# A change to a kernel

A Trainium2 kernel in raw Bass. Each change is traced through the code before it is run; then its result is given, and at the end why.

## The inputs

From the reference program:

~~~python
kernel_name = 'mk_conv_seq_d2_conv_nhwc192_r4_908793'
~~~

The reference program's inputs, by name, type and shape:

~~~text
x: float32 [32, 56, 56, 48]
L0_conv_W1: float32 [16, 48]
L0_conv_b1: float32 [16]
L0_conv_W2: float32 [16, 16]
L0_conv_b2: float32 [16]
L0_conv_mask_token: float32 [8, 16]
L0_conv_Wh: float32 [2304, 16]
L0_conv_bh: float32 [2304]
L0_conv_Wd: float32 [16, 48]
L0_conv_bd: float32 [16]
L0_conv_Wu: float32 [48, 16]
L0_conv_bu: float32 [48]
L1_conv_ln1_g: float32 [48]
L1_conv_ln1_b: float32 [48]
L1_conv_w_qkv: float32 [48, 144]
L1_conv_b_qkv: float32 [144]
L1_conv_bias_table: float32 [169, 6]
L1_conv_w_proj: float32 [48, 48]
L1_conv_b_proj: float32 [48]
L1_conv_ln2_g: float32 [48]
L1_conv_ln2_b: float32 [48]
L1_conv_w_ffn1: float32 [3, 3, 48, 192]
L1_conv_bn1_scale: float32 [192]
L1_conv_bn1_shift: float32 [192]
L1_conv_w_ffn2: float32 [1, 1, 192, 48]
L1_conv_bn2_scale: float32 [48]
L1_conv_bn2_shift: float32 [48]
~~~

## The kernel

This version passes the check below. Parts that the changes do not touch are left out, as marked.

~~~python
from contextlib import ExitStack
import numpy as np
import concourse.bass as bass
from concourse import mybir
F32 = mybir.dt.float32
F32R = mybir.dt.float32r
ALU = mybir.AluOpType
ACT = mybir.ActivationFunctionType
AX = mybir.AxisListType
B, H, W, C = 32, 56, 56, 48
D, M = 16, 8
WS, SHIFT, HEADS = 7, 3, 6
HD = C // HEADS
HID = 4 * C
N = WS * WS
NWC = W // WS
HW = H * W
SCALE = 0.17677669529663687
EPS = 1e-3
TAPS = 9
GI = 128 // D
# ... lines 22 to 25 left out
T1 = R1 * W
C1 = H // R1
FIRST = 2
STORES = 5
BO = 64
PP = BO + C
# ... lines 32 to 38 stand in the diff
TY = WS * YW
XP = W + SHIFT
class Pack:
    def __init__(self, shapes):
        self.place, self.width = {}, 0
        for name, (rows, cols) in shapes.items():
            self.place[name] = (rows, self.width, cols)
            self.width += cols
    def at(self, tile, name):
        rows, start, cols = self.place[name]
# ... lines 49 to 51 left out
        for name, (rows, start, cols) in self.place.items():
# ... lines 53 to 60 left out
})
PACK2 = Pack({
    "wq": (PP, PP), "wk": (PP, PP), "wv": (PP, 2 * C), "wvd": (PP, PP), "wp": (PP, PP),
# ... lines 64 to 71 stand in the diff
    "s1": (HID // 2, 2), "t1": (HID // 2, 2), "s2": (C, 1), "t2": (C, 1),
})
def layer0(nc, x, pack, x1s):
    ctx = ExitStack()
    with ctx:
        def sb(name, shape, dtype=F32):
            return ctx.enter_context(nc.sbuf_tensor(name, shape, dtype))
        def sem(name):
            return ctx.enter_context(nc.semaphore(name))
# ... lines 81 to 93 left out
        part = sb("part", [128, C1])
# ... lines 95 to 103 left out
        ps = [ctx.enter_context(nc.psum_tensor(f"pa{i}", [128, 512], F32)) for i in range(8)]
# ... lines 105 to 113 left out
        lmax_done, nmax_done, exp_done, rsum_done, msel_done = (
# ... lines 115 to 119 left out
        def w(name):
            return PACK1.at(cw, name)
# ... lines 122 to 125 left out
        block = ctx.enter_context(nc.Block())
        @block.sync
        def _(sp):
# ... lines 129 to 133 left out
            def store(k, g):
                wrap = SHIFT * W
                for start, end, chunks in ((0, 3, 3), (3, 5, 5), (5, RC - 1, C1)):
                    sp.wait_ge(x1_done, (g * C1 + chunks) * PAIRS + 1)
                    for p in range(PAIRS):
                        pair = g * PAIRS + p
                        sp.dma_start(x1s[start:end, pair, :, :].rearrange("n c t -> c n t"),
                                     xt[k][:, p, wrap + start * T2:wrap + end * T2].rearrange(
                                         "c (n t) -> c n t", n=end - start)).then_inc(x_out[k], 16)
                        if start == 0:
                            sp.dma_start(x1s[RC - 1, pair, :, T2 - wrap:T2], xt[k][:, p, 0:wrap]).then_inc(x_out[k], 16)
                        if end == RC - 1:
                            sp.dma_start(x1s[RC - 1, pair, :, 0:T2 - wrap], xt[k][:, p, wrap + end * T2:HW]).then_inc(x_out[k], 16)
# ... lines 147 to 172 left out
        def _(pe):
            pe.wait_ge(weights_in, 16)
            pe.wait_ge(wu_set, 1)
            with pe.Fori(0, GROUPS // 2) as gg:
                for k in range(2):
                    g = gg * 2 + k
                    pe.wait_ge(x_in[k], gg * (PAIRS * 16) + PAIRS * 16)
                    for c in range(C1 + 2):
                        if c == FIRST:
                            pe.wait_ge(x_rest_in[k], gg * (PAIRS * 16) + PAIRS * 16)
                        if c < C1:
                            if c == 1:
                                pe.wait_ge(x1_done, g * (C1 * PAIRS) + 1)
                            for p in range(PAIRS):
                                if c >= 2 and p % 2 == 0:
                                    pe.wait_ge(relu_done, (g * C1 + c - 2) * 2 + p // 2 + 1)
                                mm = pe.matmul(ps[2 * (c % 2) + p // 2][64 * (p % 2):64 * (p % 2) + 64, 0:T1],
# ... lines 190 to 242 left out
        def _(act):
            act.wait_ge(weights_in, 16)
            act.wait_ge(pad_zero, 1)
            with act.Fori(0, GROUPS // 2) as gg:
                for k in range(2):
                    g = gg * 2 + k
                    for c in range(C1 + 1):
                        if c < C1:
                            if c >= 2:
                                act.wait_ge(down_split, g * C1 + c - 1)
                            for q in range(2):
                                act.wait_ge(in_mm, (g * C1 + c) * 2 + q + 1)
                                for i in range(2):
                                    rows = slice(64 * q + 32 * i, 64 * q + 32 * i + 32)
                                    ins = act.activation(mid[rows, c % 2, :], ps[2 * (c % 2) + q][64 * i + 32:64 * i + 64, 0:T1],
# ... lines 258 to 262 left out
                        if c >= 1:
                            act.wait_ge(w2_done, g * C1 + c)
                            act.activation(feat[:, cols(c - 1)], ps[4 + (c - 1) % 2][:, 0:T1], ACT.Identity,
                                           bias=w("b2")).then_inc(feat_done, 1)
# ... lines 267 to 277 left out
        def _(dve):
# ... lines 279 to 283 left out
            with dve.Fori(0, GROUPS // 2) as gg:
                for k in range(2):
                    g = gg * 2 + k
                    for c in range(C1 + 2):
                        if c < C1:
                            if c >= 2:
                                dve.wait_ge(w2_done, g * C1 + c - 1)
                            for q in range(2):
                                dve.wait_ge(down_done, (g * C1 + c) * 2 + q + 1)
                                for i in range(2):
                                    rows = slice(64 * q + 32 * i, 64 * q + 32 * i + 32)
                                    ins = dve.tensor_scalar(hidden[rows, c % 2, :], ps[2 * (c % 2) + q][64 * i:64 * i + 32, 0:T1],
# ... lines 296 to 310 left out
                    for c in range(C1):
# ... lines 312 to 314 left out
                        dve.tensor_tensor_reduce(out=hidden[:, c % 2, :], in0=ps[6 + c % 2][:, 0:T1], in1=feat[:, cols(c)],
                                                 scale=1.0, scalar=0.0, op0=ALU.mult, op1=ALU.add,
# ... lines 317 to 332 left out
                    for i in range(GI):
                        ins = dve.tensor_scalar(cwt_hi[:, :, i, :], cw_hi[:, :, :], image[:, i:i + 1], None, op0=ALU.mult)
                    ins.then_inc(cwt_hi_set, 1)
                    dve.wait_ge(cw_lo_set, g + 1)
                    for i in range(GI):
                        ins = dve.tensor_scalar(cwt_lo[:, :, i, :], cw_lo[:, :, :], image[:, i:i + 1], None, op0=ALU.mult)
# ... lines 339 to 345 left out
def attention(nc, x1s, pack, x2s, ys):
    ctx = ExitStack()
    with ctx:
        def sb(name, shape, dtype=F32):
            return ctx.enter_context(nc.sbuf_tensor(name, shape, dtype))
        def sem(name):
            return ctx.enter_context(nc.semaphore(name))
        cw = sb("cw2", [128, PACK2.width])
        wqs, wks, wvs = sb("wqs", [PP, PP]), sb("wks", [PP, PP]), sb("wvs", [PP, 2 * C])
        bqs, bks, bvs, bps = sb("bqs", [PP, 1]), sb("bks", [PP, 1]), sb("bvs", [PP, 1]), sb("bps", [PP, 1])
        bias = sb("bias", [2 * N, 2, 2, HN])
        xin = [sb(f"xin{a}", [PP, WS, XP]) for a in range(2)]
        xres = [sb(f"xres{a}", [PP, WS, W]) for a in range(2)]
        xc = sb("xc", [PP, T2])
        sum_r = sb("sum_r", [PP, PP], F32R)
        sq = sb("sq", [PP, T2])
        sq_hi, sq_lo = sb("sq_hi", [PP, T2], F32R), sb("sq_lo", [PP, T2], F32R)
        sq2_hi, sq2_lo = sb("sq2_hi", [PP, T2], F32R), sb("sq2_lo", [PP, T2], F32R)
        lnv = sb("lnv", [PP, T2])
        rstd = sb("rstd", [PP, T2])
        h = sb("h", [PP, NWC, 2, N])
# ... lines 367 to 380 stand in the diff
        ps_s = [ctx.enter_context(nc.psum_tensor(f"ps_s{i}", [128, 512], F32)) for i in range(3)]
        ps_t = ctx.enter_context(nc.psum_tensor("ps_t", [128, 2, 512], F32))
# ... lines 383 to 388 stand in the diff
        sq_split, sq2_split = sem("sq_split"), sem("sq2_split")
# ... lines 390 to 408 stand in the diff
        def each_chunk(body):
            split = (RC - 1) * pairs // 2
            last = CHUNKS // 2 - 1
# ... lines 412 to 417 left out
            body(CHUNKS - 2, last, 0, 1)
            body(CHUNKS - 1, last, 1, 1)
        def at_edges(n):
# ... lines 421 to 426 stand in the diff
        @block.sync
        def _(sp):
            sp.dma_start(cw[:, :], pack).then_inc(weights_in, 16)
            def load(n, a):
                for i in range(2):
                    sp.dma_start(xin[a][BO * i:BO * i + C, :, 0:W],
                                 x1s[n, C * i:C * i + C, :].rearrange("c (r n) -> c r n", r=WS)).then_inc(x_in[a], 16)
            def store(n, a):
                sp.wait_ge(x2_set, n + 1)
                sp.wait_ge(y_set, n + 1)
                for i in range(2):
                    sp.dma_start(x2s[n, C * i:C * i + C, :].rearrange("c (r n) -> c r n", r=WS),
                                 xo[a][BO * i:BO * i + C, :, :]).then_inc(x2_out[a], 16)
# ... lines 440 to 458 stand in the diff
                sp.wait_ge(y_out[a], CHUNKS // 2 * 32)
        @block.gpsimd
        def _(pool):
            for a in range(2):
                ins = pool.memset(xin[a][:, :, :], 0.0)
# ... lines 464 to 479 stand in the diff
                pool.tensor_tensor(sq_lo[:, :], sq[:, :], sq_hi[:, :], ALU.subtract).then_inc(sq_split, 1)
# ... lines 481 to 492 stand in the diff
                    pool.wait_ge(s_mm, n * NWC - NWC)
                for win in range(NWC):
# ... lines 495 to 506 stand in the diff
                    pool.wait_ge(y_out[a], m * 32)
                pool.tensor_tensor(y[a][:, :, 1:1 + W], xc2[:, :].rearrange("c (r n) -> c r n", r=WS),
                                   rstd2[:, :].rearrange("c (r n) -> c r n", r=WS), ALU.mult).then_inc(ymul_done, 1)
            def body(n, m, a, low):
                before2, before, after, after2 = at_edges(n)
                if after:
# ... lines 513 to 534 stand in the diff
        def _(pe):
            pe.wait_ge(weights_in, 16)
            for i, name in enumerate(("wq", "wk", "wvd")):
                mm = pe.matmul(ps_m[0][0:PP, i:i + 1], w(name), w("be1"), start=True, stop=True)
            mm.then_inc(bias_mm, 1)
            pe.wait_ge(biases, 3)
            pe.matmul(ps_m[0][0:PP, 3:4], w("wp"), bvs[:, :], start=True, stop=True).then_inc(bp_mm, 1)
            pe.wait_ge(pad_set, 1)
            pe.wait_ge(folded, 3)
            def scores(n, d, a):
# ... lines 545 to 547 left out
                for win in (2 * d, 2 * d + 1):
                    if win >= 3:
                        pe.wait_ge(s_biased, n * NWC + win - 2)
                    elif at_edges(n)[1]:
                        pe.wait_ge(s_biased, n * NWC + (-1, 0, -2)[win])
                    pe.matmul(ps_s[win % 3][0:2 * N, 0:HN], qbd[a][:, win, :],
                              kex[a][:, win, :, :].rearrange("c h k -> c (h k)"), start=True, stop=True).then_inc(s_mm, 1)
            def transposes(n, d):
                t = n * DUOS + d
                pe.wait_ge(exp_done, t + 1)
                if not isinstance(n, int) or t >= 1:
                    pe.wait_ge(pt_set, t)
                for i in range(2):
                    for j in range(HEADS // 2):
# ... lines 562 to 581 stand in the diff
                pe.matmul(ps_m[bank][0:PP, 0:T2], sum_r[:, :], hi[:, :], start=True, stop=False)
                pe.matmul(ps_m[bank][0:PP, 0:T2], sum_r[:, :], lo[:, :], start=False, stop=True).then_inc(signal, 1)
            def center(n, a):
                pe.wait_ge(wrapped, n + 1)
                misc(0, w("center"), xin[a][:, :, SHIFT:XP], center_mm)
# ... lines 587 to 589 left out
            def queries(n):
                pe.wait_ge(h_done, n + 1)
                misc(1, wqs[:, :], h[:, :, 0, :], q_mm)
            def keys(n):
                misc(0, wks[:, :], h[:, :, 0, :], k_mm)
            def value_rows(n, half):
                if half == 0:
                    pe.wait_ge(h_twice, n + 1)
                    pe.wait_ge(q_set, n * 2 + 2)
                else:
                    pe.wait_ge(k_set, n + 1)
                for i in range(4):
                    win = 4 * half + i
# ... lines 603 to 614 stand in the diff
            def variance2(n):
                pe.wait_ge(sq2_split, n + 1)
                sum_squares(1, sq2_hi, sq2_lo, var2_mm)
# ... lines 618 to 625 stand in the diff
                if before:
                    transposes(n - 1, 3)
                if before2:
# ... lines 629 to 666 stand in the diff
            pe.wait_ge(ln_done, 1)
            keys(0)
            pe.wait_ge(vones_set, 1)
            value_rows(0, 0)
            value_rows(0, 1)
# ... lines 672 to 685 stand in the diff
        @block.scalar
        def _(act):
            act.preload_act_table_set("natural_log_exp_and_others")
            def wrap(n, m, a):
                act.wait_ge(x_in[a], m * 32 + 32)
                act.activation(xin[a][:, :, W:XP], xin[a][:, :, 0:SHIFT], ACT.Copy).then_inc(wrapped, 1)
            def centered(n):
# ... lines 693 to 699 stand in the diff
                act.activation(sq_hi[:, :], ps_m[0][0:PP, 0:T2], ACT.Square).then_inc(squared, 1)
            def ln(n):
                act.wait_ge(var_mm, n + 1)
                act.activation(lnv[:, :], ps_m[0][0:PP, 0:T2], ACT.Ln, bias=w("eps"), scale=1 / C).then_inc(ln_done, 1)
            def rsqrt(n):
                act.wait_ge(ln_done, n + 1)
                act.activation(rstd[:, :], lnv[:, :], ACT.Exp, scale=-0.5).then_inc(rstd_done, 1)
            def queries(n, a):
                act.wait_ge(q_mm, n + 1)
                if at_edges(n)[0]:
                    act.wait_ge(s_mm, n * NWC - NWC)
                for i in range(2):
                    rows = slice(BO * i, BO * i + C)
                    act.activation(qbd[a][rows, :, i * N:(i + 1) * N], ps_m[1][rows, 0:T2].rearrange("c (w k) -> c w k", w=NWC),
                                   ACT.Identity, bias=bqs[rows, :]).then_inc(q_set, 1)
            def keys(n):
                act.wait_ge(k_mm, n + 1)
                if at_edges(n)[1]:
# ... lines 718 to 747 stand in the diff
                if at_edges(n)[1]:
                    act.wait_ge(ymul_done, n)
                act.activation(xc2[:, :], ps_m[1][0:PP, 0:T2], ACT.Copy).then_inc(xc2_copied, 1)
                act.activation(sq2[:, :], ps_m[1][0:PP, 0:T2], ACT.Square)
                act.activation(sq2_hi[:, :], ps_m[1][0:PP, 0:T2], ACT.Square).then_inc(squared2, 1)
            def ln2(n):
                act.wait_ge(var2_mm, n + 1)
                act.activation(lnv2[:, :], ps_m[1][0:PP, 0:T2], ACT.Ln, bias=w("eps"), scale=1 / C).then_inc(ln2_done, 1)
            def rsqrt2(n):
                act.wait_ge(ln2_done, n + 1)
# ... lines 758 to 763 stand in the diff
                    transposed(n - 1, 2)
                    exps(n - 1, 3)
                if after:
                    centered(n + 1)
                if before:
                    transposed(n - 1, 3)
                if after:
                    squares()
# ... lines 772 to 779 stand in the diff
                if after:
                    rsqrt(n + 1)
                if before2:
                    ln2(n - 2)
                exps(n, 1)
                if before2:
# ... lines 786 to 800 stand in the diff
            wrap(0, 0, 0)
            wrap(1, 0, 1)
            centered(0)
            squares()
            ln(0)
# ... lines 806 to 810 left out
            n = CHUNKS - 1
            transposed(n, 2)
            exps(n, 3)
            centered2(n - 1)
# ... lines 815 to 830 stand in the diff
            dve.tensor_scalar(wks[:, :], w("wk"), w("g1"), None, op0=ALU.mult).then_inc(folded, 1)
            dve.tensor_scalar(wvs[:, :], w("wv"), w("g1"), None, op0=ALU.mult).then_inc(folded, 1)
            masked = w("masked").rearrange("q (s k) -> q s k", s=4)
            for s in range(4):
                dve.tensor_tensor(bias[:, s // 2, s % 2, :].rearrange("q (h k) -> q h k", h=HEADS),
                                  w("rel").rearrange("q (h k) -> q h k", h=HEADS),
                                  masked[:, s, :].unsqueeze(1).to_broadcast([2 * N, HEADS, N]), ALU.add).then_inc(tables, 1)
            dve.wait_ge(bias_mm, 1)
            dve.tensor_scalar(bqs[:, :], ps_m[0][0:PP, 0:1], w("bq"), SCALE, op0=ALU.add, op1=ALU.mult).then_inc(biases, 1)
            dve.tensor_scalar(bks[:, :], ps_m[0][0:PP, 1:2], w("bk"), None, op0=ALU.add).then_inc(biases, 1)
            dve.tensor_scalar(bvs[:, :], ps_m[0][0:PP, 2:3], w("bv"), None, op0=ALU.add).then_inc(biases, 1)
            dve.wait_ge(bp_mm, 1)
            dve.tensor_scalar(bps[:, :], ps_m[0][0:PP, 3:4], w("bp"), None, op0=ALU.add).then_inc(biases, 1)
            dve.wait_ge(biases, 4)
            dve.wait_ge(tables, 4)
            dve.wait_ge(zeroed, 2)
            dve.engine_nop().then_inc(pad_set, 1)
            def add_tables(n, d, low):
                t = n * DUOS + d
                i = d % 2
                for k in range(2):
                    win = 2 * d + k
                    dve.wait_ge(s_mm, n * NWC + win + 1)
                    if k == 0 and (not isinstance(n, int) or t >= 2):
                        dve.wait_ge(t_mm, t - 1)
                    dve.tensor_tensor(s_sb[i][:, k, :], ps_s[win % 3][0:2 * N, 0:HN],
                                      bias[:, low, int(win == NWC - 1), :], ALU.add).then_inc(s_biased, 1)
# ... lines 858 to 867 stand in the diff
            def normalize(n):
                dve.wait_ge(rstd_done, n + 1)
                if at_edges(n)[1]:
# ... lines 871 to 938 stand in the diff
        def sb(name, shape, dtype=F32):
            return ctx.enter_context(nc.sbuf_tensor(name, shape, dtype))
        def sem(name):
            return ctx.enter_context(nc.semaphore(name))
        half = HID // 2
# ... lines 944 to 959 left out
        ps_f = [ctx.enter_context(nc.psum_tensor(f"ps_f{i}", [128, 512], F32)) for i in range(2)]
# ... lines 961 to 970 left out
        def w(name):
            return PACK3.at(cw, name)
        def by_column(tile):
            return tile[:, :].rearrange("q (k m) -> q k m", k=3)
        block = ctx.enter_context(nc.Block())
        @block.sync
        def _(sp):
            sp.dma_start(cw[:, :], pack).then_inc(weights_in, 16)
            def load_rows(pair, a, tile, first, channels, shift, move, signal):
# ... lines 980 to 982 left out
                to = (SHIFT + 1 - shift) * YW - move
# ... lines 984 to 991 left out
                to = (skip + 1 - shift) * YW
# ... lines 993 to 1032 left out
        def _(pool):
            for row in (0, H - 1):
                ins = pool.memset(ya[:, row * YW:(row + 1) * YW], 0.0)
# ... lines 1036 to 1044 left out
        def _(pe):
            def convolve(bank, a, c, k):
                rows = slice(c * R1, (c + 1) * R1)
# ... lines 1048 to 1170 left out
def program(nc, x, pack1, pack2, pack3, out):
    scratch = (RC, B // 2, 2 * C, T2)
    x1s = nc.dram_tensor("x1_chunks", scratch, F32, kind="Internal").ap()
# ... lines 1174 to 1180 left out
def packed_layer0(W1, b1, W2, b2, mask_token, Wh, bh, Wd, bd, Wu, bu):
# ... lines 1182 to 1199 left out
    return PACK1.filled({
        "w1d": w1d, "w2": w2, "mt": mt, "wh": wh, "bh": bht, "wu": wu,
        "b1": np.tile(b1, GI), "b2": np.tile(b2, GI), "bd": np.tile(bd, GI), "bu": np.tile(bu, 2),
# ... lines 1203 to 1205 left out
def both(v):
    out = np.zeros((PP,) + v.shape[1:], np.float32)
    out[0:C] = v
    out[BO:PP] = v
    return out
# ... lines 1211 to 1215 left out
def packed_attention(ln1_g, ln1_b, w_qkv, b_qkv, bias_table, w_proj, b_proj, ln2_g, ln2_b):
    r, c = (v.reshape(-1) for v in np.meshgrid(np.arange(WS), np.arange(WS), indexing="ij"))
    place = (r[:, None] - r[None, :] + WS - 1) * (2 * WS - 1) + (c[:, None] - c[None, :] + WS - 1)
    rel = bias_table[place].transpose(0, 2, 1)
    cut = WS - SHIFT
    row_cut = (r[:, None] < cut) != (r[None, :] < cut)
    col_cut = (c[:, None] < cut) != (c[None, :] < cut)
    none = np.zeros((N, N), bool)
    masked = np.stack([none, col_cut, row_cut, row_cut | col_cut], 1) * np.float32(-100.0)
    wv = np.zeros((PP, 2 * C), np.float32)
# ... lines 1226 to 1239 stand in the diff
        "wvd": diagonal(w_qkv[:, third[2]]), "wp": diagonal(w_proj),
        "g1": both(ln1_g), "be1": both(ln1_b), "bq": both(b_qkv[third[0]]), "bk": both(b_qkv[third[1]]),
# ... lines 1242 to 1249 stand in the diff
    half = HID // 2
    taps = w_ffn1.transpose(1, 0, 2, 3)
    wa = taps.reshape(3, 3 * C, HID)[:, 0:128].transpose(1, 0, 2)
    wb = both(taps[:, 2, rest:].reshape(C, HID))
    wf2 = w_ffn2.reshape(2, half, C).transpose(1, 0, 2)
    return PACK3.filled({
        "wa": wa, "wb": wb, "wf2": wf2, "s1": bn1_scale.reshape(2, half).T, "t1": bn1_shift.reshape(2, half).T,
# ... lines 1257 to 1278 left out
~~~

## The check

Each version is built for the chip and then run in the instruction-level simulator with its race detector on. The run must end, and the outputs must be finite and agree with the reference within bounds. A version can fail by a data race, a semaphore race, a deadlock, NaN or inf, wrong values, a read of memory that it has not written, or a refusal by the build. The simulator fills memory that was never written with NaN and refuses most reads of bytes that still belong to an earlier tile.

## Change 1, to the kernel above

~~~diff
--- before.py
+++ after.py
@@ -32,7 +32,8 @@
 T2 = WS * W
 RC = H // WS
 CHUNKS = RC * B // 2
-OP = BO + C + HEADS
+QP = BO + N
+VW = 2 * HD + 2
 HN = HEADS * N
 DUOS = NWC // 2
 YW = W + 2
@@ -64,8 +65,7 @@
     "g1": (PP, 1), "be1": (PP, 1), "bq": (PP, 1), "bk": (PP, 1), "bv": (PP, 1), "bp": (PP, 1),
     "g2": (PP, 1), "be2": (PP, 1), "rel": (2 * N, HN), "masked": (2 * N, 4 * N),
     "center": (PP, PP), "sum": (PP, PP), "head": (PP, HEADS), "eps": (PP, 1),
-    "couple": (2 * N, 2), "vones": (2 * N, HEADS // 2 * HEADS), "den": (OP, PP),
-    "ident": (2 * N, 2 * N),
+    "couple": (2 * N, 2), "own": (2 * N, 2 * HD), "ident": (2 * N, 2 * N), "pick": (QP, 2 * N),
 })
 PACK3 = Pack({
     "wa": (128, 3 * HID), "wb": (PP, HID), "wf2": (HID // 2, 2 * C),
@@ -367,14 +367,13 @@
         ks = sb("ks", [PP, NWC, N])
         qbd = [sb(f"qbd{a}", [PP, NWC, 2 * N]) for a in range(2)]
         kex = [sb(f"kex{a}", [PP, NWC, HEADS, N]) for a in range(2)]
-        vex = [sb(f"vex{a}", [2 * N, NWC, HEADS // 2, 2 * BO]) for a in range(2)]
+        vs = [sb(f"vs{a}", [2 * N, NWC * 2 * (HEADS // 2), VW]) for a in range(2)]
         s_sb = [sb(f"s{i}", [2 * N, 2, HN]) for i in range(2)]
         mx = [sb(f"mx{i}", [2 * N, 2, HEADS]) for i in range(2)]
-        pt = [sb(f"pt{i}", [2 * N, 2 * HN + OP - 2 * N]) for i in range(2)]
-        osb = [sb(f"osb{a}", [OP, WS, W]) for a in range(2)]
-        lnd = sb("lnd", [PP, T2])
-        rden = sb("rden", [PP, T2])
-        odiv = sb("odiv", [PP, T2])
+        pt = [sb(f"pt{d}", [2 * N, 2, HEADS // 2, 2, N]) for d in range(DUOS)]
+        rden = [sb(f"rden{half}", [QP, 4 * HEADS]) for half in range(2)]
+        on = [sb(f"on{a}", [QP, NWC, C]) for a in range(2)]
+        ot = sb("ot", [PP, WS, W])
         xo = [sb(f"xo{a}", [PP, WS, W]) for a in range(2)]
         xc2, sq2, lnv2, rstd2 = sb("xc2", [PP, T2]), sb("sq2", [PP, T2]), sb("lnv2", [PP, T2]), sb("rstd2", [PP, T2])
         y = [sb(f"y{a}", [PP, WS, YW]) for a in range(2)]
@@ -383,6 +382,7 @@
         ps_o = ctx.enter_context(nc.psum_tensor("ps_o", [128, 512], F32))
         ps_m = [ctx.enter_context(nc.psum_tensor(f"ps_m{i}", [128, 512], F32)) for i in range(2)]
         weights_in, xin_zeroed, zeroed, vones_set = sem("at_weights_in"), sem("xin_zeroed"), sem("at_zeroed"), sem("vones_set")
+        o_rows_set = sem("o_rows_set")
         folded, bias_mm, biases, bp_mm, tables, pad_set = (
             sem("folded"), sem("bias_mm"), sem("biases"), sem("bp_mm"), sem("tables"), sem("pad_set"))
         sum_set = sem("sum_set")
@@ -390,19 +390,21 @@
         x_in = [sem(f"at_x_in{a}") for a in range(2)]
         x2_out = [sem(f"x2_out{a}") for a in range(2)]
         y_out = [sem(f"y_out{a}") for a in range(2)]
-        wrapped, xres_set = sem("wrapped"), sem("xres_set")
+        xres_in = [sem(f"xres_in{a}") for a in range(2)]
+        wrapped = sem("wrapped")
         center_mm, xc_copied, squared, var_mm, ln_done, rstd_done, h_done, h_twice = (
             sem("center_mm"), sem("xc_copied"), sem("squared"), sem("var_mm"), sem("ln_done"), sem("rstd_done"), sem("h_done"),
             sem("h_twice"))
         q_mm, q_set, k_mm, k_set, v_mm, v_set, kex_set = (
             sem("q_mm"), sem("q_set"), sem("k_mm"), sem("k_set"), sem("v_mm"), sem("v_set"), sem("kex_set"))
-        o_set, den_mm, lnd_done, rden_set, odiv_set, proj_mm, x2_set = (
-            sem("o_set"), sem("den_mm"), sem("lnd_done"), sem("rden_set"), sem("odiv_set"), sem("proj_mm"), sem("x2_set"))
+        rden_set, o_set, ot_mm, ot_set, proj_mm, x2_set = (
+            sem("rden_set"), sem("o_set"), sem("ot_mm"), sem("ot_set"), sem("proj_mm"), sem("x2_set"))
         center2_mm, xc2_copied, squared2, var2_mm, ln2_done, rstd2_done, ymul_done, y_set = (
             sem("center2_mm"), sem("xc2_copied"), sem("squared2"), sem("var2_mm"), sem("ln2_done"), sem("rstd2_done"),
             sem("ymul_done"), sem("y_set"))
-        s_mm, s_biased, max_done, shifted, exp_done, t_mm, pt_set, pv_mm = (
-            sem("s_mm"), sem("s_biased"), sem("max_done"), sem("shifted"), sem("exp_done"), sem("t_mm"), sem("pt_set"), sem("pv_mm"))
+        s_mm, s_biased, max_done, shifted, pool_shifted, exp_done, t_mm, pt_set, pv_mm = (
+            sem("s_mm"), sem("s_biased"), sem("max_done"), sem("shifted"), sem("pool_shifted"), sem("exp_done"), sem("t_mm"),
+            sem("pt_set"), sem("pv_mm"))
         def w(name):
             return PACK2.at(cw, name)
         pairs = B // 2
@@ -421,6 +423,8 @@
             if isinstance(n, int):
                 return n >= 2, n >= 1, n + 1 < CHUNKS, n + 2 < CHUNKS
             return True, True, True, True
+        def by_head(tile):
+            return tile[:, :, :].rearrange("q w (h k) -> q (w h) k", h=HEADS)
         def windows(ap):
             return ap.rearrange("c (r w k) -> c w r k", r=WS, w=NWC)
         block = ctx.enter_context(nc.Block())
@@ -440,19 +444,31 @@
                     sp.dma_start(ys[n, C * i:C * i + C, :].rearrange("c (r n) -> c r n", r=WS),
                                  y[a][BO * i:BO * i + C, :, :]).then_inc(y_out[a], 16)
             def load_ahead(n, a):
-                sp.wait_ge(xres_set, n + 1)
                 sp.wait_ge(center_mm, n + 1)
                 load(n + 2, a)
+            def load_residual(n, a):
+                if at_edges(n)[0]:
+                    sp.wait_ge(x2_set, n - 1)
+                for i in range(2):
+                    sp.dma_start(xres[a][BO * i:BO * i + C, :, :],
+                                 x1s[n, C * i:C * i + C, :].rearrange("c (r n) -> c r n", r=WS)).then_inc(xres_in[a], 16)
             sp.wait_ge(xin_zeroed, 1)
             load(0, 0)
             load(1, 1)
-            load_ahead(0, 0)
-            load_ahead(1, 1)
+            sp.wait_ge(zeroed, 2)
+            for n in range(2):
+                load_residual(n, n)
+            for n in range(2):
+                load_ahead(n, n)
             with sp.Fori(1, CHUNKS // 2 - 1) as m:
                 for a in range(2):
                     load_ahead(m * 2 + a, a)
+                    load_residual(m * 2 + a, a)
                     store(m * 2 + a - 2, a)
-            for n in range(CHUNKS - 4, CHUNKS):
+            for n in range(CHUNKS - 2, CHUNKS):
+                load_residual(n, n % 2)
+                store(n - 2, n % 2)
+            for n in range(CHUNKS - 2, CHUNKS):
                 store(n, n % 2)
             for a in range(2):
                 sp.wait_ge(x2_out[a], CHUNKS // 2 * 32)
@@ -464,16 +480,13 @@
             ins.then_inc(xin_zeroed, 1)
             for a in range(2):
                 pool.memset(qbd[a][:, :, :], 0.0)
-                pool.memset(y[a][:, :, :], 0.0)
-                ins = pool.memset(pt[a][:, 2 * HN:], 0.0)
+                pool.memset(xres[a][:, :, :], 0.0)
+                ins = pool.memset(y[a][:, :, :], 0.0)
             ins.then_inc(zeroed, 1)
-            pool.wait_ge(zeroed, 2)
             pool.wait_ge(weights_in, 16)
-            ones = w("vones").rearrange("q (j h) -> q j h", j=HEADS // 2)
             for a in range(2):
-                for win in range(NWC):
-                    for o in (C, BO + C):
-                        ins = pool.tensor_copy(vex[a][:, win, :, o:o + HEADS], ones)
+                ins = pool.tensor_copy(vs[a][:, :, 2 * HD:VW],
+                                       w("couple").unsqueeze(1).to_broadcast([2 * N, NWC * 2 * (HEADS // 2), 2]))
             ins.then_inc(vones_set, 1)
             def split_squares(n):
                 pool.wait_ge(squared, n + 1)
@@ -481,12 +494,17 @@
             def split_squares2(n):
                 pool.wait_ge(squared2, n + 1)
                 pool.tensor_tensor(sq2_lo[:, :], sq2[:, :], sq2_hi[:, :], ALU.subtract).then_inc(sq2_split, 1)
-            def twice(n):
-                pool.wait_ge(rstd_done, n + 1)
+            def before_twice(n):
+                pool.wait_ge(h_done, n + 1)
                 if at_edges(n)[1]:
                     pool.wait_ge(v_mm, n * 2)
-                pool.tensor_tensor(h[:, :, 1, :].rearrange("c w (r k) -> c w r k", r=WS), windows(xc[:, :]), windows(rstd[:, :]),
-                                   ALU.mult).then_inc(h_twice, 1)
+            def twice():
+                pool.tensor_copy(h[:, :, 1, :], h[:, :, 0, :]).then_inc(h_twice, 1)
+            def shift(n):
+                pool.wait_ge(max_done, n * DUOS + 2)
+                pool.tensor_tensor(by_head(s_sb[1]), by_head(s_sb[1]),
+                                   mx[1][:, :, :].rearrange("q w h -> q (w h)").unsqueeze(2).to_broadcast([2 * N, 2 * HEADS, N]),
+                                   ALU.subtract).then_inc(pool_shifted, 1)
             def keys(n, a):
                 pool.wait_ge(k_set, n + 1)
                 if at_edges(n)[0]:
@@ -495,12 +513,6 @@
                     pool.tensor_tensor(kex[a][:, win, :, :],
                                        ks[:, win, :].unsqueeze(1).to_broadcast([PP, HEADS, N]),
                                        w("head").unsqueeze(2).to_broadcast([PP, HEADS, N]), ALU.mult).then_inc(kex_set, 1)
-            def divide(n, a):
-                pool.wait_ge(rden_set, n + 1)
-                if at_edges(n)[1]:
-                    pool.wait_ge(proj_mm, n)
-                pool.tensor_tensor(odiv[:, :], osb[a][0:PP, :, :].rearrange("c r n -> c (r n)"), rden[:, :],
-                                   ALU.mult).then_inc(odiv_set, 1)
             def normalize2(n, m, a):
                 pool.wait_ge(rstd2_done, n + 1)
                 if at_edges(n)[0]:
@@ -513,22 +525,23 @@
                     split_squares(n + 1)
                 if before2:
                     split_squares2(n - 2)
+                shift(n)
+                if after:
+                    before_twice(n + 1)
+                if before2:
                     normalize2(n - 2, m - 1, a)
                 if after:
-                    twice(n + 1)
-                if before:
-                    divide(n - 1, 1 - a)
-                if after:
+                    twice()
                     keys(n + 1, 1 - a)
             split_squares(0)
-            twice(0)
+            before_twice(0)
+            twice()
             keys(0, 0)
             body.engine = pool
             each_chunk(body)
             last = CHUNKS // 2 - 1
             split_squares2(CHUNKS - 2)
             normalize2(CHUNKS - 2, last, 0)
-            divide(CHUNKS - 1, 1)
             split_squares2(CHUNKS - 1)
             normalize2(CHUNKS - 1, last, 1)
         @block.tensor
@@ -562,20 +575,29 @@
                         part = slice(j * 2 * N, (j + 1) * 2 * N)
                         mm = pe.transpose(ps_t[0:2 * N, i, part], s_sb[d % 2][:, i, part], w("ident"))
                 mm.then_inc(t_mm, 1)
-            def values(n, d, a):
-                t = n * DUOS + d
-                pe.wait_ge(pt_set, t + 1)
-                if d == 0:
+            def values(n, half, a):
+                pe.wait_ge(pt_set, n * DUOS + 2 * half + 2)
+                if half == 0:
                     pe.wait_ge(v_set, n * 2 + 2)
-                if d % 2 == 0 and (not isinstance(n, int) or t >= 2):
-                    pe.wait_ge(o_set, n * 2 + d // 2)
-                for i in range(2):
-                    win = 2 * d + i
+                if not isinstance(n, int) or n * 2 + half >= 1:
+                    pe.wait_ge(o_set, n * 2 + half)
+                for i in range(4):
+                    win = 4 * half + i
                     for j in range(HEADS // 2):
-                        start = i * HN + j * 2 * N
-                        mm = pe.matmul(ps_o[0:OP, (win % 4) * OP:(win % 4 + 1) * OP], vex[a][:, win, j, 0:OP],
-                                       pt[d % 2][:, start:start + OP], start=j == 0, stop=j == HEADS // 2 - 1)
+                        for img in range(2):
+                            block = (win * 2 + img) * (HEADS // 2) + j
+                            mm = pe.matmul(ps_o[BO * img:BO * img + N, (i * (HEADS // 2) + j) * VW:(i * (HEADS // 2) + j + 1) * VW],
+                                           pt[win // 2][:, win % 2, j, img, :], vs[a][:, block, :], start=True, stop=True)
                 mm.then_inc(pv_mm, 1)
+            def outputs(n, a):
+                pe.wait_ge(o_set, n * 2 + 2)
+                if at_edges(n + 1)[2]:
+                    pe.wait_ge(v_set, n * 2 + 5)
+                for win in range(NWC):
+                    for img in range(2):
+                        mm = pe.matmul(ps_m[1][BO * img:BO * img + C, win * N:(win + 1) * N], on[a][:, win, :],
+                                       w("pick")[:, img * N:(img + 1) * N], start=True, stop=True)
+                mm.then_inc(ot_mm, 1)
             def misc(bank, lhs, rhs, signal):
                 pe.matmul(ps_m[bank][0:PP, 0:T2], lhs, rhs, start=True, stop=True).then_inc(signal, 1)
             def sum_squares(bank, hi, lo, signal):
@@ -603,12 +625,9 @@
                     mm = pe.matmul(ps_m[1 - half][0:2 * N, i * 2 * C:(i + 1) * 2 * C],
                                    h[:, win, :, :].rearrange("c i k -> c (i k)"), wvs[:, :], start=True, stop=True)
                 mm.then_inc(v_mm, 1)
-            def denominators(n, a):
-                pe.wait_ge(o_set, n * 2 + 2)
-                misc(0, w("den"), osb[a][:, :, :].rearrange("c r n -> c (r n)"), den_mm)
             def project(n):
-                pe.wait_ge(odiv_set, n + 1)
-                misc(1, w("wp"), odiv[:, :], proj_mm)
+                pe.wait_ge(ot_set, n + 1)
+                misc(1, w("wp"), ot[:, :, :], proj_mm)
             def center2(n, a):
                 pe.wait_ge(x2_set, n + 1)
                 misc(1, w("center"), xo[a][:, :, :], center2_mm)
@@ -618,8 +637,6 @@
             def body(n, m, a, low):
                 before2, before, after, _ = at_edges(n)
                 scores(n, 0, a)
-                if before:
-                    values(n - 1, 2, 1 - a)
                 pe.wait_ge(v_set, n * 2 + 2)
                 if after:
                     center(n + 1, 1 - a)
@@ -629,38 +646,33 @@
                     center2(n - 2, a)
                 scores(n, 1, a)
                 if before:
-                    values(n - 1, 3, 1 - a)
+                    values(n - 1, 1, 1 - a)
                 if after:
                     variance(n + 1)
                 transposes(n, 0)
                 scores(n, 2, a)
                 if before2:
                     variance2(n - 2)
-                values(n, 0, a)
-                if before2:
                     pe.wait_ge(ln2_done, n - 1)
                 if after:
                     pe.wait_ge(ln_done, n + 2)
                     queries(n + 1)
-                if before:
-                    denominators(n - 1, 1 - a)
                 transposes(n, 1)
                 scores(n, 3, a)
                 if after:
-                    if before:
-                        pe.wait_ge(lnd_done, n)
                     keys(n + 1)
                     value_rows(n + 1, 0)
-                values(n, 1, a)
+                values(n, 0, a)
+                if before:
+                    outputs(n - 1, 1 - a)
                 if after:
                     value_rows(n + 1, 1)
                 transposes(n, 2)
                 if before:
-                    if after:
-                        pe.wait_ge(v_set, n * 2 + 3)
                     project(n - 1)
             pe.wait_ge(biases, 4)
             pe.wait_ge(sum_set, 1)
+            pe.wait_ge(o_rows_set, 1)
             center(0, 0)
             variance(0)
             queries(0)
@@ -672,14 +684,12 @@
             body.engine = pe
             each_chunk(body)
             n = CHUNKS - 1
-            values(n, 2, 1)
             center2(n - 1, 0)
             transposes(n, 3)
             variance2(n - 1)
-            values(n, 3, 1)
-            pe.wait_ge(lnd_done, n)
-            denominators(n, 1)
+            values(n, 1, 1)
             pe.wait_ge(ln2_done, n)
+            outputs(n, 1)
             project(n)
             center2(n, 1)
             variance2(n)
@@ -693,7 +703,6 @@
                 act.wait_ge(center_mm, n + 1)
                 if at_edges(n)[1]:
                     act.wait_ge(h_done, n)
-                    act.wait_ge(h_twice, n)
                 act.activation(xc[:, :], ps_m[0][0:PP, 0:T2], ACT.Copy).then_inc(xc_copied, 1)
             def squares():
                 act.activation(sq[:, :], ps_m[0][0:PP, 0:T2], ACT.Square)
@@ -718,30 +727,24 @@
                     act.wait_ge(kex_set, n * NWC)
                 act.activation(ks[:, :, :], ps_m[0][0:PP, 0:T2].rearrange("c (w k) -> c w k", w=NWC),
                                ACT.Identity, bias=bks[:, :]).then_inc(k_set, 1)
-            def outputs(n, half, a):
-                act.wait_ge(pv_mm, n * DUOS + 2 * half + 2)
-                for i, rows in enumerate((slice(0, BO), slice(BO, OP))):
-                    ins = act.activation(
-                        osb[a][rows, :, half * 4 * WS:(half + 1) * 4 * WS].rearrange("c r (w k) -> c w r k", w=4),
-                        ps_o[rows, 0:4 * OP].rearrange("c (w n) -> c w n", w=4)[:, :, i * N:(i + 1) * N].rearrange(
-                            "c w (r k) -> c w r k", r=WS), ACT.Copy)
-                ins.then_inc(o_set, 1)
-            def reciprocals(n):
-                act.wait_ge(den_mm, n + 1)
-                act.activation(lnd[:, :], ps_m[0][0:PP, 0:T2], ACT.Ln).then_inc(lnd_done, 1)
-                act.wait_ge(lnd_done, n + 1)
+            def outputs(n):
+                act.wait_ge(ot_mm, n + 1)
                 if at_edges(n)[1]:
-                    act.wait_ge(odiv_set, n)
-                act.activation(rden[:, :], lnd[:, :], ACT.Exp, scale=-1.0).then_inc(rden_set, 1)
+                    act.wait_ge(proj_mm, n)
+                act.activation(ot[:, :, :].rearrange("c r (w k) -> c w r k", w=NWC),
+                               ps_m[1][0:PP, 0:T2].rearrange("c (w r k) -> c w r k", w=NWC, r=WS), ACT.Copy).then_inc(ot_set, 1)
             def exps(n, d):
-                act.wait_ge(shifted, n * DUOS + d + 1)
+                if d == 1:
+                    act.wait_ge(pool_shifted, n + 1)
+                else:
+                    act.wait_ge(shifted, n * (DUOS - 1) + (1, 0, 2, 3)[d])
                 act.activation(s_sb[d % 2][:, :, :], s_sb[d % 2][:, :, :], ACT.Exp).then_inc(exp_done, 1)
             def transposed(n, d):
                 t = n * DUOS + d
                 act.wait_ge(t_mm, t + 1)
-                if not isinstance(n, int) or t >= 2:
-                    act.wait_ge(pv_mm, t - 1)
-                act.activation(pt[d % 2][:, 0:2 * HN].rearrange("q (w n) -> q w n", w=2), ps_t[0:2 * N, :, 0:HN],
+                if at_edges(n)[1]:
+                    act.wait_ge(pv_mm, n * 2 + d // 2 - 1)
+                act.activation(pt[d][:, :, :, :, :].rearrange("q w j i n -> q w (j i n)"), ps_t[0:2 * N, :, 0:HN],
                                ACT.Copy).then_inc(pt_set, 1)
             def centered2(n):
                 act.wait_ge(center2_mm, n + 1)
@@ -758,6 +761,10 @@
                 if at_edges(n)[1]:
                     act.wait_ge(ymul_done, n)
                 act.activation(rstd2[:, :], lnv2[:, :], ACT.Exp, scale=-0.5).then_inc(rstd2_done, 1)
+            def y_affine(n, a):
+                act.wait_ge(ymul_done, n + 1)
+                act.activation(y[a][:, :, 1:1 + W], y[a][:, :, 1:1 + W], ACT.Identity, bias=w("be2"),
+                               scale=w("g2")).then_inc(y_set, 1)
             def body(n, m, a, low):
                 before2, before, after, after2 = at_edges(n)
                 if before:
@@ -772,8 +779,6 @@
                 exps(n, 0)
                 if before2:
                     centered2(n - 2)
-                if before:
-                    outputs(n - 1, 1, 1 - a)
                 if after:
                     ln(n + 1)
                 transposed(n, 0)
@@ -786,15 +791,16 @@
                     rsqrt2(n - 2)
                 if after:
                     queries(n + 1, 1 - a)
-                if before:
-                    reciprocals(n - 1)
                 transposed(n, 1)
                 exps(n, 2)
+                if before2:
+                    y_affine(n - 2, a)
                 if after:
                     keys(n + 1)
                 if after2:
                     wrap(n + 2, m + 1, a)
-                outputs(n, 0, a)
+                if before:
+                    outputs(n - 1)
             act.wait_ge(weights_in, 16)
             act.wait_ge(zeroed, 2)
             act.wait_ge(xin_zeroed, 1)
@@ -815,16 +821,18 @@
             transposed(n, 3)
             ln2(n - 1)
             rsqrt2(n - 1)
-            outputs(n, 1, 1)
-            reciprocals(n)
+            outputs(n)
+            y_affine(n - 1, 0)
             centered2(n)
             ln2(n)
             rsqrt2(n)
+            y_affine(n, 1)
         @block.vector
         def _(dve):
             for a in range(2):
-                ins = dve.memset(vex[a][:, :, :, :], 0.0)
+                ins = dve.memset(vs[a][:, :, :], 0.0)
             ins.then_inc(zeroed, 1)
+            dve.memset(ps_o[BO // 2:BO, :], 1.0).then_inc(o_rows_set, 1)
             dve.wait_ge(weights_in, 16)
             dve.tensor_copy(sum_r[:, :], w("sum")).then_inc(sum_set, 1)
             dve.tensor_scalar(wqs[:, :], w("wq"), w("g1"), SCALE, op0=ALU.mult, op1=ALU.mult).then_inc(folded, 1)
@@ -858,10 +866,14 @@
             def shift(n, d):
                 t = n * DUOS + d
                 i = d % 2
-                s4 = s_sb[i][:, :, :].rearrange("q w (h k) -> q (w h) k", h=HEADS)
+                s4 = by_head(s_sb[i])
                 dve.wait_ge(s_biased, n * NWC + 2 * d + 2)
                 mxi = mx[i][:, :, :].rearrange("q w h -> q (w h)")
+                if d == 3:
+                    dve.wait_ge(pool_shifted, n + 1)
                 dve.tensor_reduce(mxi, s4, AX.X, ALU.max).then_inc(max_done, 1)
+                if d == 1:
+                    return
                 dve.wait_ge(max_done, t + 1)
                 dve.tensor_tensor(s4, s4, mxi.unsqueeze(2).to_broadcast([2 * N, 2 * HEADS, N]),
                                   ALU.subtract).then_inc(shifted, 1)
@@ -871,68 +883,67 @@
                     dve.wait_ge(v_mm, n * 2)
                 dve.tensor_tensor(h[:, :, 0, :].rearrange("c w (r k) -> c w r k", r=WS), windows(xc[:, :]), windows(rstd[:, :]),
                                   ALU.mult).then_inc(h_done, 1)
+            def outputs(n, half, a):
+                part = ps_o[0:QP, 0:4 * (HEADS // 2) * VW].rearrange("q (g v) -> q g v", v=VW)
+                dve.wait_ge(pv_mm, n * 2 + half + 1)
+                if at_edges(n)[1]:
+                    dve.wait_ge(o_set, n * 2 + half - 1)
+                dve.reciprocal(rden[half][:, :].rearrange("q (g i) -> q g i", i=2), part[:, :, 2 * HD:VW]).then_inc(rden_set, 1)
+                dve.wait_ge(rden_set, n * 2 + half + 1)
+                if half == 0 and at_edges(n)[0]:
+                    dve.wait_ge(ot_mm, n - 1)
+                dve.tensor_tensor(on[a][:, 4 * half:4 * half + 4, :].rearrange("q w (j i d) -> q (w j) i d", j=HEADS // 2, i=2),
+                                  part[:, :, 0:2 * HD].rearrange("q g (i d) -> q g i d", i=2),
+                                  rden[half][:, :].rearrange("q (g i) -> q g i", i=2).unsqueeze(3).to_broadcast(
+                                      [QP, 4 * (HEADS // 2), 2, HD]), ALU.mult).then_inc(o_set, 1)
             def residual(n, m, a):
                 dve.wait_ge(proj_mm, n + 1)
-                dve.wait_ge(xres_set, n + 1)
+                dve.wait_ge(xres_in[a], m * 32 + 32)
                 if at_edges(n)[0]:
                     dve.wait_ge(x2_out[a], m * 32)
                 rolled = ps_m[1][0:PP, 0:T2].rearrange("c (r n) -> c r n", r=WS)
                 cut = W - SHIFT
-                dve.tensor_tensor(xo[a][:, :, SHIFT:W], rolled[:, :, 0:cut], xres[a][:, :, 0:cut], ALU.add)
-                dve.tensor_tensor(xo[a][:, :, 0:SHIFT], rolled[:, :, cut:W], xres[a][:, :, cut:W], ALU.add).then_inc(x2_set, 1)
-            def residual_in(n, a):
-                dve.wait_ge(wrapped, n + 1)
-                if at_edges(n)[0]:
-                    dve.wait_ge(x2_set, n - 1)
-                dve.tensor_scalar(xres[a][:, :, :], xin[a][:, :, SHIFT:XP], bps[:, 0:1], None, op0=ALU.add).then_inc(xres_set, 1)
+                dve.scalar_tensor_tensor(out=xo[a][:, :, SHIFT:W], in0=rolled[:, :, 0:cut], scalar=bps[:, 0:1],
+                                         in1=xres[a][:, :, SHIFT:W], op0=ALU.add, op1=ALU.add)
+                dve.scalar_tensor_tensor(out=xo[a][:, :, 0:SHIFT], in0=rolled[:, :, cut:W], scalar=bps[:, 0:1],
+                                         in1=xres[a][:, :, 0:SHIFT], op0=ALU.add, op1=ALU.add).then_inc(x2_set, 1)
             def value_rows(n, half, a):
                 dve.wait_ge(v_mm, n * 2 + half + 1)
                 if half == 0 and at_edges(n)[0]:
-                    dve.wait_ge(pv_mm, n * DUOS - DUOS)
-                rows = ps_m[1 - half][0:2 * N, 0:4 * 2 * C].rearrange("q (w i c) -> q w i c", w=4, i=2)
-                to = vex[a][:, half * 4:half * 4 + 4, :, :]
-                for head in range(HEADS):
-                    own = slice(head * HD, (head + 1) * HD)
-                    ins = dve.tensor_scalar(
-                        to[:, :, head // 2, 0:2 * BO].rearrange("q w (i c) -> q w i c", i=2)[:, :, :, own],
-                        rows[:, :, :, own], w("couple")[:, head % 2:head % 2 + 1], None, op0=ALU.mult)
-                ins.then_inc(v_set, 1)
-            def y_affine(n, a):
-                dve.wait_ge(ymul_done, n + 1)
-                dve.tensor_scalar(y[a][:, :, 1:1 + W], y[a][:, :, 1:1 + W], w("g2"), w("be2"),
-                                  op0=ALU.mult, op1=ALU.add).then_inc(y_set, 1)
+                    dve.wait_ge(pv_mm, n * 2 - 2)
+                blocks = 4 * 2 * (HEADS // 2)
+                dve.tensor_tensor(vs[a][:, half * blocks:(half + 1) * blocks, 0:2 * HD],
+                                  ps_m[1 - half][0:2 * N, 0:4 * 2 * C].rearrange("q (g c) -> q g c", g=blocks),
+                                  w("own").unsqueeze(1).to_broadcast([2 * N, blocks, 2 * HD]), ALU.mult).then_inc(v_set, 1)
             def body(n, m, a, low):
                 before2, before, after, _ = at_edges(n)
                 for d in range(2):
                     add_tables(n, d, low)
                     shift(n, d)
+                if before:
+                    outputs(n - 1, 1, 1 - a)
                 if after:
                     normalize(n + 1)
                 add_tables(n, 2, low)
                 shift(n, 2)
-                if before2:
-                    y_affine(n - 2, a)
                 add_tables(n, 3, low)
                 if after:
                     value_rows(n + 1, 0, 1 - a)
                 shift(n, 3)
+                outputs(n, 0, a)
                 if after:
                     value_rows(n + 1, 1, 1 - a)
                 if before:
                     residual(n - 1, m - 1 + a, 1 - a)
-                if after:
-                    residual_in(n + 1, 1 - a)
             normalize(0)
-            residual_in(0, 0)
             dve.wait_ge(vones_set, 1)
             value_rows(0, 0, 0)
             value_rows(0, 1, 0)
             body.engine = dve
             each_chunk(body)
             n = CHUNKS - 1
-            y_affine(n - 1, 0)
+            outputs(n, 1, 1)
             residual(n, CHUNKS // 2 - 1, 1)
-            y_affine(n, 1)
 def feed_forward(nc, x2s, ys, pack, out):
     ctx = ExitStack()
     with ctx:
@@ -1226,14 +1237,9 @@
     wv[0:C, 0:C] = w_qkv[:, 2 * C:]
     wv[BO:PP, C:] = w_qkv[:, 2 * C:]
     head = np.kron(np.eye(HEADS), np.ones((HD, 1)))
-    vones = np.zeros((2, N, HEADS // 2, HEADS), np.float32)
-    for j in range(HEADS // 2):
-        for i in range(2):
-            vones[i, :, j, 2 * j + i] = 1
-    den = np.zeros((OP, PP), np.float32)
-    for o in (0, BO):
-        den[o + C:o + C + HEADS, o:o + C] = head.T
-    den[C, C:BO] = 1
+    pick = np.zeros((QP, 2 * N), np.float32)
+    pick[0:N, 0:N] = np.eye(N)
+    pick[BO:QP, N:] = np.eye(N)
     third = [slice(i * C, (i + 1) * C) for i in range(3)]
     return PACK2.filled({
         "wq": diagonal(w_qkv[:, third[0]]), "wk": diagonal(w_qkv[:, third[1]]), "wv": wv,
@@ -1242,8 +1248,8 @@
         "bv": both(b_qkv[third[2]]), "bp": both(b_proj), "g2": both(ln2_g), "be2": both(ln2_b),
         "rel": np.concatenate([rel, rel]), "masked": np.concatenate([masked, masked]),
         "center": diagonal(np.eye(C) - 1 / C), "sum": diagonal(np.ones((C, C))),
-        "head": both(head), "eps": np.full(PP, EPS, np.float32), "couple": np.kron(np.eye(2), np.ones((N, 1))), "vones": vones, "den": den,
-        "ident": np.eye(2 * N),
+        "head": both(head), "eps": np.full(PP, EPS, np.float32), "couple": np.kron(np.eye(2), np.ones((N, 1))),
+        "own": np.kron(np.eye(2), np.ones((N, HD))), "ident": np.eye(2 * N), "pick": pick,
     })
 def packed_feed_forward(w_ffn1, bn1_scale, bn1_shift, w_ffn2, bn2_scale, bn2_shift):
     rest = 128 - 2 * C
~~~

### Trace

1. The hunks, in order.
- Constants: `OP` goes; `QP = BO + N` = 113 and `VW = 2 * HD + 2` = 18 arrive.
- `PACK2`: `vones` and `den` go; `own` (98 x 16) and `pick` (113 x 98) arrive.
- SBUF: `vex`, `osb`, `lnd`, `odiv` go; `vs`, four `pt`, `rden[half]`, `on`, `ot` arrive.
- Semaphores: `o_rows_set`, `xres_in`, `pool_shifted`, `ot_mm`, `ot_set` arrive; `xres_set` and the denominator chain go.
- SP: `load_residual` brings `xres` from `x1s`; `load_ahead` loses a wait.
- Pool start: it zeroes `xres`, drops `pool.wait_ge(zeroed, 2)`, and copies `couple` into `vs[a][:, :, 2 * HD:VW]`.
- Pool body: `twice` copies, `shift` subtracts for d = 1, and `divide` goes.
- PE: `values` runs per half into `ps_o`; `outputs` transposes with `pick` into `ps_m[1]`.
- ACT: `outputs` copies to `ot`; `y_affine` moves here.
- DVE: memsets `vs` and `ps_o[32:64]`; `outputs`, `residual` and `value_rows` are rewritten.
- Host packing follows these.

2. Space and shapes. `vex` gives back 2 x 12288 bytes per partition; `vs` takes 2 x 3456, and `pt` grows from 4864 to 9408. With `osb`, `lnd` and `odiv` gone the total shrinks. PSUM still holds 3 + 2 + 1 + 2 = 8 banks. `values` fills 4 * 3 * 18 = 216 columns of `ps_o`, inside 512.

3. `ps_o` rows 49 to 63 are read by `part = ps_o[0:QP, ...]`, but no matmul names them. Are they unwritten? `dve.memset(ps_o[BO // 2:BO, :], 1.0).then_inc(o_rows_set, 1)` writes rows 32 to 63, and PE has `pe.wait_ge(o_rows_set, 1)` before its chunks. Matmuls write rows 0:49 and 64:113, each with `start=True, stop=True` on its own columns. The Trainium skill's PSUM page says such a start clears bits, not data, so the ones remain. Their reciprocal is 1, and `pick` is zero on those rows. No NaN comes from there.

4. Arithmetic. Block `(win * 2 + img) * 3 + j` agrees with `value_rows`, whose column is win * 96 + img * 48 + j * 16. `own` keeps head 2j's columns for keys 0:49 and head 2j+1's for 49:98; the two `couple` columns give the two denominators. `on` takes them as (j i d), the natural channel order. For the residual, old `xres[0]` was x[3]; the new code adds `xres[a][:, :, SHIFT:W]` to `rolled[:, :, 0:cut]`, the same pairing, with `bps` as the scalar. The values agree.

5. Recounted semaphores. `pv_mm` is now 2 per chunk. `transposed(n, d)` waits n * 2 + d // 2 - 1: for n = 1, d = 2 that is 2, so `values(0, 1)` has finished with `pt[2]`. `value_rows(n, 0)` waits n * 2 - 2: for n = 2 it is 2, the last read of `vs[0]` by chunk 0. `shifted` is 3 per chunk and `exps` uses n * 3 + (1, 0, 2, 3)[d]. For `mx[1]`, DVE waits `pool_shifted` at d = 3 before rewriting it.

6. SP, first trips. Residuals 0 and 1 go out after `sp.wait_ge(zeroed, 2)`, thus after Pool's memsets of `xres`. At n = 2, `load_residual` waits `x2_set` 1, so chunk 0's residual has read `xres[0]`. The loop covers n = 2 to 125, the tail 126 and 127, and stores run 0 to 127. The lost `xres_set` wait in `load_ahead` guarded a DVE read of `xin` that no longer exists; `center_mm` covers the remaining one.

7. A middle body for deadlock. PE's `outputs(n - 1)` waits `o_set` 2n, which DVE gives before `normalize(n + 1)`; that needs `values(n - 1, 1)`, issued after `scores(n, 1)`. Its `v_set` wait of 2n + 3 is met by `value_rows(n + 1, 0)`, placed earlier on PE and ahead of `outputs(n, 0)` on DVE. ACT's `outputs(n - 1)` precedes the `project` that wants `ot_set`. Pool's `normalize2` wants `rstd2_done`, given after `exps(n, 1)`, whose `pool_shifted` comes earlier on Pool. No cycle appears. In the last chunk `after` is false and the epilogue's `ln2_done` wait of 127 protects `ps_m[1]`.

8. The removed Pool wait. `pool.wait_ge(zeroed, 2)` stood between Pool's memsets and its writes to `vex`. `zeroed` reaches 2 only when both Pool and DVE have finished memsets. Which DVE memset feeds it now? `ins = dve.memset(vs[a][:, :, :], 0.0)` for both a, then `ins.then_inc(zeroed, 1)`. It covers all 18 columns of each block, 16 and 17 included.

9. What does Pool write now? `pool.tensor_copy(vs[a][:, :, 2 * HD:VW], w("couple")...)`, columns 16 and 17 of all 48 blocks on partitions 0:98. These are bytes that DVE's memset also writes. The one wait left between Pool's memsets and this copy is `pool.wait_ge(weights_in, 16)`.

10. Does `weights_in` order DVE's memset indirectly? It is incremented by `sp.dma_start(cw[:, :], pack).then_inc(weights_in, 16)`, the first instruction of SP's stream, ahead of any SP wait. DVE's memsets precede DVE's own `weights_in` wait, but nothing from DVE reaches Pool by that point. SP's `zeroed` wait and ACT's `zeroed` wait come back to Pool only through later work such as `squared`. Pool's earlier memsets use time but create no order; the skill's overview has engines running in parallel unless a semaphore stands between them.

11. Can a later line close it? `dve.wait_ge(vones_set, 1)` orders later DVE work after the copy, not the memset before it. `dve.wait_ge(zeroed, 2)` is DVE waiting on Pool, the wrong direction. The two writes to `vs` stay unordered on every schedule. If the memset landed last, the denominators would be zero and the reciprocal inf; in likely timing Pool's many memsets come first, so values may well be right, yet the pair is unordered.

12. Weighing. The new per-chunk counts, shapes, space and values hold. The write-write pair on `vs` columns 16:18, between DVE's start memset and Pool's `couple` copy, has lost its only ordering wait and stands at the start of attention, before any result depends on it. The race detector should report it whatever the timing, ahead of any NaN. The forecast is a data race.

Verdict before the run: it fails with a data race (chance of passing: 5 in 100).

### Result

The version failed with a data race.

~~~text
RaceCondition: Single-core race (core 0)
WRITE(vs0) without proper synchronization with prior op WRITE(vs0) which is DVE instruction #444, but this WRITE is only synchronized with DVE instructions through #443.
Prior Instruction I-4799 : DVE Memset out=[dt.float32@vs0_set:[[864, 98], [1, 864]]] mode=Const constant=0 
Current Instruction I-2513 :  PL TensorCopy wait:S[at_weights_in]>=16 out=[dt.float32@vs0_set+16:[[864, 98], [18, 48], [1, 2]]] in=[dt.float32@cw2_set+1273:[[1487, 98], [0, 48], [1, 2]]] 
~~~

## Trying a fix

Steps 8 to 11 found it: DVE Memset I-4799 (#444) on `vs0` and Pool TensorCopy I-2513 at `vs0_set+16` overlap, while I-2513 waits only on `at_weights_in`. Pool again needs `zeroed` at 2 before copying; no other printed line needs mending.

~~~diff
--- before.py
+++ after.py
@@ -484,4 +484,5 @@
                 ins = pool.memset(y[a][:, :, :], 0.0)
             ins.then_inc(zeroed, 1)
+            pool.wait_ge(zeroed, 2)
             pool.wait_ge(weights_in, 16)
             for a in range(2):
~~~

`zeroed` gets one increment from Pool's last `y` memset and one from DVE's last `vs` memset, so a wait for 2 puts both `couple` copies after both memsets. DVE waits for nothing printed before its increment, so the wait cannot deadlock, and no space or count changes. The remaining risk is a second fault that the early stop hid; the per-chunk counts, `ps_m[1]` reuse and `xres` loads recount cleanly. Chance of passing: 90 in 100.

The patched version passed the check.

The run confirms that the restored wait ends the report and that no second fault shows in the check; the patched version was not run on a chip. The patch cures the fault with the order that stood before the change. It gives up one part of the change, the deleted wait, and any overlap of Pool's copies with DVE's `vs` memsets. Narrowing those memsets to columns `0:2 * HD` is another place to mend, untested.

## Why change 1 failed

Two writes to the same bytes by different engines need an order; the message reports a pair that has none. Before the change, the deleted `pool.wait_ge(zeroed, 2)` gave it for `vex`: each engine raised `zeroed` once, so 2 included DVE's memsets.

A chip is exposed too: the Trainium skill's architecture page says engines synchronise only through semaphores and calls unsynced access to the same memory a real hazard.

The trace in hindsight. The forecast was right. Steps 8 to 10 decided it: the deleted `pool.wait_ge(zeroed, 2)` and the `weights_in` wait that was left. Step 7's "No cycle appears" rests partly on left-out lines in `scores` and `each_chunk`. The patched version, which adds only the one wait, passed, so the rest of the change, which steps 2 to 7 recount, holds in the simulator. The inf that step 11 describes was not run.

To carry over. When a change deletes a semaphore wait, list the accesses that the wait ordered, by other engines and by the waiting engine itself (on TensorE, only matmul writes from another row tile than a later matmul write of the same tiling mode), in the code as it stands after the change. For each that shares bytes with a later access that the wait held back, where at least one of the two is a write, or that shares a PSUM bank and quadrant with such a later access by another engine, reads included, check that another chain of waits or a drain still orders the pair.
